# Per-half completion semaphores for the attention-output reload in a hand-synchronised transformer layer

A Trainium2 kernel in raw Bass, reviewed for correctness before it was run.

## The reference

~~~python
import numpy as np
import jax
import jax.numpy as jnp
def _softmax(x, axis=-1):
    return jax.nn.softmax(x, axis=axis)
def _gelu(x):
    return jax.nn.gelu(x, approximate=True)
def _silu(x):
    return jax.nn.silu(x)
def _sigmoid(x):
    return jax.nn.sigmoid(x)
def _layernorm(x, axis=-1, eps=1e-05):
    m = jnp.mean(x, axis=axis, keepdims=True)
    v = jnp.var(x, axis=axis, keepdims=True)
    return (x - m) / jnp.sqrt(v + eps)
def _scatter_add(tgt, idx, src, axis=0):
    return tgt.at[idx].add(src)
def _segment_sum(src, seg, n):
    return jax.ops.segment_sum(src, seg, n)
kernel_name = 'mk_seq_postln_d1_jaxref_r4_9f0d09'
def setup_inputs(seed: int=0):
    np.random.seed(seed)
    _w = jnp.asarray
    def _L0_attn_setup():
        import jax, jax.numpy as jnp
        import numpy as np
        NUM_HEADS = 16
        LORA_SCALE = 32.0 / 8.0
        ROPE_BASE = 10000.0
        def make_sincos(seq_len, dim):
            pos = jnp.arange(seq_len, dtype=jnp.float32)
            i = jnp.arange(0, dim, 2, dtype=jnp.float32) / dim
            theta = pos[:, None] / ROPE_BASE ** i[None, :]
            return (jnp.sin(theta), jnp.cos(theta))
        def apply_rope(x, sin, cos):
            x_even = x[..., 0::2]
            x_odd = x[..., 1::2]
            rot_even = x_even * cos - x_odd * sin
            rot_odd = x_even * sin + x_odd * cos
            return jnp.stack([rot_even, rot_odd], axis=-1).reshape(x.shape)
        key = jax.random.key(seed)
        ks = jax.random.split(key, 9)
        B, T, D, R = (4, 512, 256, 8)
        s = 1.0 / np.sqrt(D)
        return {'query': jax.random.normal(ks[0], (B, T, D), dtype=jnp.float32), 'wq': jax.random.normal(ks[1], (D, D), dtype=jnp.float32) * s, 'wk': jax.random.normal(ks[2], (D, D), dtype=jnp.float32) * s, 'wv': jax.random.normal(ks[3], (D, D), dtype=jnp.float32) * s, 'wo': jax.random.normal(ks[4], (D, D), dtype=jnp.float32) * s, 'Aq': jax.random.normal(ks[5], (D, R), dtype=jnp.float32) * s, 'Bq': jax.random.normal(ks[6], (R, D), dtype=jnp.float32) * 0.01, 'Av': jax.random.normal(ks[7], (D, R), dtype=jnp.float32) * s, 'Bv': jax.random.normal(ks[8], (R, D), dtype=jnp.float32) * 0.01}
    _L0_attn_in = _L0_attn_setup()
    def _L0_ffn_setup():
        import jax, jax.numpy as jnp
        import numpy as np
        D_MODEL = 256
        EXPANSION = 4
        D_HIDDEN = D_MODEL * EXPANSION
        NUM_STAGES = int(np.log2(D_HIDDEN))
        def butterfly(y, weights, dim):
            lead = y.shape[:-1]
            for stage in range(weights.shape[0]):
                s = 2 ** stage
                nb = dim // (2 * s)
                yr = y.reshape(*lead, nb, 2, s)
                a = yr[..., 0, :]
                b = yr[..., 1, :]
                w = weights[stage].reshape(nb, s, 2, 2)
                na = w[..., 0, 0] * a + w[..., 0, 1] * b
                nb2 = w[..., 1, 0] * a + w[..., 1, 1] * b
                y = jnp.stack([na, nb2], axis=-2).reshape(*lead, dim)
            return y
        key = jax.random.key(seed)
        ks = jax.random.split(key, 6)
        B, S = (4, 512)
        x = jax.random.normal(ks[0], (B, S, D_MODEL), jnp.float32)
        W_exp = jax.random.normal(ks[1], (D_MODEL, D_HIDDEN), jnp.float32) * 0.02
        b_exp = jnp.zeros((D_HIDDEN,), jnp.float32)
        up_weights = jax.random.normal(ks[2], (NUM_STAGES, D_HIDDEN // 2, 2, 2), jnp.float32) * 0.02
        up_bias = jnp.zeros((D_HIDDEN,), jnp.float32)
        down_weights = jax.random.normal(ks[3], (NUM_STAGES, D_HIDDEN // 2, 2, 2), jnp.float32) * 0.02
        W_con = jax.random.normal(ks[4], (D_HIDDEN, D_MODEL), jnp.float32) * 0.02
        b_con = jnp.zeros((D_MODEL,), jnp.float32)
        down_bias = jnp.zeros((D_MODEL,), jnp.float32)
        return dict(x=x, W_exp=W_exp, b_exp=b_exp, up_weights=up_weights, up_bias=up_bias, down_weights=down_weights, W_con=W_con, b_con=b_con, down_bias=down_bias)
    _L0_ffn_in = _L0_ffn_setup()
    _d = {'L0_attn_query': _L0_attn_in['query'], 'L0_attn_wq': _L0_attn_in['wq'], 'L0_attn_wk': _L0_attn_in['wk'], 'L0_attn_wv': _L0_attn_in['wv'], 'L0_attn_wo': _L0_attn_in['wo'], 'L0_attn_Aq': _L0_attn_in['Aq'], 'L0_attn_Bq': _L0_attn_in['Bq'], 'L0_attn_Av': _L0_attn_in['Av'], 'L0_attn_Bv': _L0_attn_in['Bv'], 'L0_ffn_W_exp': _L0_ffn_in['W_exp'], 'L0_ffn_b_exp': _L0_ffn_in['b_exp'], 'L0_ffn_up_weights': _L0_ffn_in['up_weights'], 'L0_ffn_up_bias': _L0_ffn_in['up_bias'], 'L0_ffn_down_weights': _L0_ffn_in['down_weights'], 'L0_ffn_W_con': _L0_ffn_in['W_con'], 'L0_ffn_b_con': _L0_ffn_in['b_con'], 'L0_ffn_down_bias': _L0_ffn_in['down_bias']}
    _x0 = _d['L0_attn_query']
    _d['L0_attn_query'] = jax.random.normal(jax.random.fold_in(jax.random.key(seed), 1), (16, 512, 256), dtype=_x0.dtype)
    del _x0
    return _d
def reference(L0_attn_query, L0_attn_wq, L0_attn_wk, L0_attn_wv, L0_attn_wo, L0_attn_Aq, L0_attn_Bq, L0_attn_Av, L0_attn_Bv, L0_ffn_W_exp, L0_ffn_b_exp, L0_ffn_up_weights, L0_ffn_up_bias, L0_ffn_down_weights, L0_ffn_W_con, L0_ffn_b_con, L0_ffn_down_bias):
    def _L0_attn_ref(query, wq, wk, wv, wo, Aq, Bq, Av, Bv):
        import jax, jax.numpy as jnp
        import numpy as np
        NUM_HEADS = 16
        LORA_SCALE = 32.0 / 8.0
        ROPE_BASE = 10000.0
        def make_sincos(seq_len, dim):
            pos = jnp.arange(seq_len, dtype=jnp.float32)
            i = jnp.arange(0, dim, 2, dtype=jnp.float32) / dim
            theta = pos[:, None] / ROPE_BASE ** i[None, :]
            return (jnp.sin(theta), jnp.cos(theta))
        def apply_rope(x, sin, cos):
            x_even = x[..., 0::2]
            x_odd = x[..., 1::2]
            rot_even = x_even * cos - x_odd * sin
            rot_odd = x_even * sin + x_odd * cos
            return jnp.stack([rot_even, rot_odd], axis=-1).reshape(x.shape)
        B, T, D = query.shape
        H = NUM_HEADS
        dh = D // H
        q = query @ wq + query @ Aq @ Bq * LORA_SCALE
        k = query @ wk
        v = query @ wv + query @ Av @ Bv * LORA_SCALE
        def split(x):
            return x.reshape(B, T, H, dh).transpose(0, 2, 1, 3)
        q, k, v = (split(q), split(k), split(v))
        sin, cos = make_sincos(T, dh)
        q = apply_rope(q, sin, cos)
        k = apply_rope(k, sin, cos)
        scores = jnp.einsum('bhqd,bhkd->bhqk', q, k) / jnp.sqrt(jnp.float32(dh))
        causal = jnp.triu(jnp.ones((T, T), dtype=bool), k=1)
        scores = jnp.where(causal[None, None], jnp.float32(-1000000000.0), scores)
        attn = jax.nn.softmax(scores, axis=-1)
        out = jnp.einsum('bhqk,bhkd->bhqd', attn, v)
        out = out.transpose(0, 2, 1, 3).reshape(B, T, D)
        return out @ wo
    def _L0_ffn_ref(x, W_exp, b_exp, up_weights, up_bias, down_weights, W_con, b_con, down_bias):
        import jax, jax.numpy as jnp
        import numpy as np
        D_MODEL = 256
        EXPANSION = 4
        D_HIDDEN = D_MODEL * EXPANSION
        NUM_STAGES = int(np.log2(D_HIDDEN))
        def butterfly(y, weights, dim):
            lead = y.shape[:-1]
            for stage in range(weights.shape[0]):
                s = 2 ** stage
                nb = dim // (2 * s)
                yr = y.reshape(*lead, nb, 2, s)
                a = yr[..., 0, :]
                b = yr[..., 1, :]
                w = weights[stage].reshape(nb, s, 2, 2)
                na = w[..., 0, 0] * a + w[..., 0, 1] * b
                nb2 = w[..., 1, 0] * a + w[..., 1, 1] * b
                y = jnp.stack([na, nb2], axis=-2).reshape(*lead, dim)
            return y
        h = jnp.einsum('bsd,dh->bsh', x, W_exp) + b_exp
        h = butterfly(h, up_weights, D_HIDDEN)
        h = jax.nn.gelu(h + up_bias, approximate=False)
        h = butterfly(h, down_weights, D_HIDDEN)
        y = jnp.einsum('bsh,hd->bsd', h, W_con) + b_con
        return y + down_bias
    x = L0_attn_query
    x = _layernorm(x + _L0_attn_ref(x, L0_attn_wq, L0_attn_wk, L0_attn_wv, L0_attn_wo, L0_attn_Aq, L0_attn_Bq, L0_attn_Av, L0_attn_Bv), axis=-1)
    x = _layernorm(x + _L0_ffn_ref(x, L0_ffn_W_exp, L0_ffn_b_exp, L0_ffn_up_weights, L0_ffn_up_bias, L0_ffn_down_weights, L0_ffn_W_con, L0_ffn_b_con, L0_ffn_down_bias), axis=-1)
    return x
_drawn_inputs = setup_inputs
def setup_inputs(seed=0):
    import zlib
    import numpy as np
    out = dict(_drawn_inputs(seed))
    spreads = {'L0_ffn_b_exp': (0.0, 0.1),
     'L0_ffn_up_bias': (0.0, 0.1),
     'L0_ffn_b_con': (0.0, 0.1),
     'L0_ffn_down_bias': (0.0, 0.1)}
    factors = {'L0_attn_Aq': 3.421, 'L0_attn_Bq': 3.472, 'L0_attn_Av': 3.265, 'L0_attn_Bv': 3.17}
    for name, (base, spread) in spreads.items():
        noise = np.random.default_rng([zlib.crc32(name.encode()), seed]).standard_normal(out[name].shape)
        drawn = base * np.exp(spread * noise) if base else spread * noise
        out[name] = jnp.asarray(drawn.astype(out[name].dtype))
    for name, factor in factors.items():
        out[name] = (out[name] * factor).astype(out[name].dtype)
    return out
~~~

## The kernel before

This version failed with a semaphore race:

~~~text
SemaphoreRace: Pool (I-7884) waits for semaphore $111 oc_in >= 464, which can be met by SP (I-876) (incremented it to 464) and also by SP (I-891) (incremented it to 480): on hardware the wait may pass after either.
~~~

Parts that the change does not touch are left out, as marked.

~~~python
import concourse.bass as bass
from concourse import mybir
from contextlib import ExitStack
FP32 = mybir.dt.float32
BF16 = mybir.dt.bfloat16
F32R = mybir.dt.float32r
ALU = mybir.AluOpType
ACT = mybir.ActivationFunctionType
AX = mybir.AxisListType
B, T, D = 16, 512, 256
H, DH = 16, 16
HID = 1024
P = 128
NT = T // P
KD = D // P
NHT = HID // P
GH = 4
NG = H // GH
UG = 5
NU = NG * UG
LEAD = 8
R = 8
HP = H // 2
GP = GH // 2
ROWS = P // 2
NK = 3 * DH
NM = 2
EPS = 1e-5
LORA = 4.0
SCALE = 0.25
STAGES_IN = 7
STAGES_X = 3
NPAIR = HID // 2
DMA = 16
def spread(when, kind, first, per):
    return [(when, first + k, kind, sum(per[:k]), c) for k, c in enumerate(per)]
SETUP_UNITS = (
# ... lines 38 to 42 left out
LATE = ("SMOC", "RCP", "REC", "RB", "ON", "XRES", "WO", "LNS", "LNA", "LNB", "XT", "W1", "GE", "W2", "W2B", "W2E",
# ... lines 44 to 188 left out
ST_BANK = [m % 4 for m in range(2 * NU)]
ST_BEFORE = [max(k - 2 * NU * (k >= m) for k in range(2 * NU) if ST_BANK[k] == ST_BANK[m])
             for m in range(2 * NU)]
PER = {"PV": NG, "QK": 4, "V": 2, "MT": NG, "WO": 2, "XT": KD, "W1": NHT, "W2": NT, "UM": NHT, "UT": 4, "DM": NHT}
SHARED = [(kind, b - 5, n) for kind, b, n in steps(5, True) if kind in PER]
BANK = {(kind, n): k % 2 for k, (kind, _, n) in enumerate(SHARED)}
BANK.update({(kind, n): n % 2 for kind in ("UM", "UT", "DM") for n in range(PER[kind])})
BANK.update({(kind, n): BANK["W2", n] for kind in ("W2B", "W2E") for n in range(NT)})
BANK.update({("OE", n): BANK["PV", n] for n in range(NG)})
def layer(nc, xT_d, x_d, wqk_d, wv_d, lora_d, wo_d, wexpT_d, upin_d, dnin_d, wx_d, bx_d, wcon_d,
          bout_d, cs_d, ident_d, mask_d, out_d):
    ctx = ExitStack()
    with ctx:
        def sb(name, shape, dt=FP32):
            return ctx.enter_context(nc.sbuf_tensor(name, shape, dt))
        def pb(name, shape, dt=FP32):
            return ctx.enter_context(nc.psum_tensor(name, shape, dt))
        def sem(name):
            return ctx.enter_context(nc.semaphore(name))
        q_st = sb("q_st", [P, HP, T], F32R)
        k_st = sb("k_st", [P, HP, T], F32R)
        pT = sb("pT", [P, 2, UG, 2 * T])
        xT_hi = sb("xT_hi", [P, KD, T], F32R)
        xT_lo = sb("xT_lo", [P, KD, T], F32R)
        cs = sb("cs", [P, 2, T])
        rope_in = sb("rope_in", [P, 4, T])
        rot = sb("rot", [P, 2, 2, T])
        rot_hi = sb("rot_hi", [P, 2, 2, T], F32R)
        v_new = sb("v_new", [P, NT, D])
        v_aug = sb("v_aug", [P, NT, H, 2 * DH])
        o_raw = sb("o_raw", [P, T])
        o_c = sb("o_c", [P, 2, T])
        r_b = sb("r_b", [P, 2, T])
        s_m = sb("s_m", [64, 64])
        r_m = sb("r_m", [64, 64])
        x_res = sb("x_res", [P, NT, D])
        x1T_hi = sb("x1T_hi", [P, KD, T], F32R)
        x1T_lo = sb("x1T_lo", [P, KD, T], F32R)
        gact = sb("gact", [P, NHT, T])
        y = sb("y", [P, NT, D])
        m_raw = sb("m_raw", [P, 2, GP, NT])
        m_pad = sb("m_pad", [P, P], F32R)
        m_row = sb("m_row", [NM * GH * NT, P])
        wqk_hi = sb("wqk_hi", [P, KD, 4 * P], F32R)
        wqk_lo = sb("wqk_lo", [P, KD, 4 * P], F32R)
        wv_hi = sb("wv_hi", [P, KD, D], F32R)
        wv_lo = sb("wv_lo", [P, KD, D], F32R)
        w1_hi = sb("w1_hi", [P, KD, HID], F32R)
        w1_lo = sb("w1_lo", [P, KD, HID], F32R)
        wo = sb("wo", [P, KD, D])
        bias_out = sb("bias_out", [P, D])
        gbias = sb("gbias", [P, NHT])
        ident = sb("ident", [P, P])
        eye = sb("eye", [P, ROWS], BF16)
        maskb = sb("maskb", [P, 2, P], BF16)
        stats = sb("stats", [P, 2, NT, 6])
        mv = sb("mv", [P, 2, NT, 2])
        ve = sb("ve", [P, 2, NT])
        rstd = sb("rstd", [P, 2, NT])
        mhalf = sb("mhalf", [P, NT])
        w_x = sb("w_x", [P, 2, STAGES_X, 4, 4])
        b_x = sb("b_x", [P, 2, NHT])
        b_t = sb("b_t", [P, 2, 4])
        b_u = sb("b_u", [P, 2, 4])
        with ExitStack() as before_w2:
            win_dn = before_w2.enter_context(nc.sbuf_tensor("win_dn", [P, 2, HID], FP32))
            tmp_x = before_w2.enter_context(nc.sbuf_tensor("tmp_x", [P, 2, D], FP32))
        w2 = sb("w2", [P, NHT, D])
        ga = gact[:, :, :].rearrange("p a c -> p (a c)")
        mat = [[ga[:, (2 * k + j) * HID:(2 * k + j + 1) * HID] for j in range(2)]
               for k in range(2)]
        wqk = pT[:, 0, 0, :].rearrange("p (k c) -> p k c", k=KD)
        wv = pT[:, 0, 1, 0:KD * D].rearrange("p (k c) -> p k c", k=KD)
        lora = pT[0:R, 0, 2, :].rearrange("p (a c) -> p a c", a=4)
        mask = pT[:, 0, 3, 0:2 * P]
        b_out = pT[:, 0, 3, T:2 * T].rearrange("p (a c) -> p a c", a=2)
        o_flat = o_c[:, :, :].rearrange("p a c -> p (a c)")
        y_flat = y[:, :, :].rearrange("p a c -> p (a c)")
        win = [[o_flat, y_flat], [win_dn[:, 0, :], win_dn[:, 1, :]]]
        half_up = (y, x_res)
        tile_up = [half_up[t // 4][:, t % 4, :] for t in range(NHT)]
        tile_dn = [ga[:, t * D:(t + 1) * D] for t in range(NHT)]
        xT = r_b
        m_part = m_pad[:, 0:NM * GH * NT].rearrange("p (r a x t) -> p r a x t", r=2, a=NM, x=GP)
        ps_t = pb("ps_t", [P, 4, T])
        ps_s = pb("ps_s", [P, 2, T])
        ps_m = pb("ps_m", [P, 2, T])
        ps_lora = [ps_t[:, n, 0:D] for n in range(4)]
        qk_scr = nc.dram_tensor("qk_scr", (B, 2, 3, DH, H, T), FP32, kind="Internal").ap()
        o_scr = nc.dram_tensor("o_scr", (B, NG, P, T), FP32, kind="Internal").ap()
        m_scr = nc.dram_tensor("m_scr", (B, NG, NM * GH * NT, P), FP32, kind="Internal").ap()
        r_scr = nc.dram_tensor("r_scr", (B, 2, 8, T), FP32, kind="Internal").ap()
        xT_in = sem("xT_in")
        xres_in = [sem(f"xres{n}_in") for n in range(2)]
        st_done, exp_done, mask_done = sem("st_done"), sem("exp_done"), sem("mask_done")
        s_done, max_done, msplit = sem("s_done"), sem("max_done"), sem("msplit")
        raw_out = sem("raw_out")
        sm_in, oc_in, rcp_done, rec_out = sem("sm_in"), sem("oc_in"), sem("rcp_done"), sem("rec_out")
        rb_in, on_done = sem("rb_in"), sem("on_done")
        xh_done, xl_done, x1h_done = sem("xT_hi_done"), sem("xT_lo_done"), sem("x1T_hi_done")
        mrow_out, mrow_in = sem("mrow_out"), sem("mrow_in")
        done = {k: sem(f"{k}_done") for k in PER}
        evac = {k: sem(f"{k}_evac") for k in PER}
        evac_w1 = [sem("W1_evac_act"), sem("W1_evac_dve")]
        rope_done, high_done, low_done = sem("rope_done"), sem("rot_hi_done"), sem("rot_lo_done")
        qk_out, ones = sem("qk_out"), sem("ones")
        fill = [sem(f"fill{g}") for g in range(NG)]
        vcopy = sem("vcopy")
        st6 = [sem("ln1_stats"), sem("ln2_stats")]
        mv2 = [sem("ln1_mv"), sem("ln2_mv")]
        ve1 = [sem("ln1_ve"), sem("ln2_ve")]
        pw1 = [sem("ln1_pow"), sem("ln2_pow")]
        lnd = [sem("ln1_done"), sem("ln2_done")]
        x1b_done, gelu_done, out_sent = sem("x1b_done"), sem("gelu_done"), sem("out_sent")
        c_in, wx_in, c_ready = sem("c_in"), sem("wx_in"), sem("c_ready")
        w_in = [sem("wqk_in"), sem("wv_in")]
        lo_in, cs_in, wz_in = sem("lora_in"), sem("cos_in"), sem("w_con_in")
        we_in = [sem(f"w_exp{k}_in") for k in range(2)]
        lora_mm, lora_add = sem("lora_mm"), sem("lora_add")
        win_in = [[sem(f"{w}_w{half}_in") for half in range(2)] for w in ("up", "down")]
        bf = [sem("up_stage"), sem("down_stage")]
        bx = [sem("up_cross"), sem("down_cross")]
        bt = [sem("up_products"), sem("down_products")]
        bb = sem("bias_stage")
        w_hi, w_lo = sem("w_hi"), sem("w_lo")
        w1h_done = sem("w1_hi_done")
        pool_c = sem("pool_c")
        passed = {nc.sync: sem("sp_passed"), nc.vector: sem("dve_passed"), nc.gpsimd: sem("pool_passed")}
        FILLN = 4 * DMA
        QKN = 6 * DMA
        N_WX = 2
        block = ctx.enter_context(nc.Block())
        def each(eng, one):
            for i in (-1, 0, 1, 2, 3):
                for s in steps(i, True):
                    one(s)
            with eng.Fori(4, B - 1) as i:
                for s in steps(i, False):
                    one(s)
            for s in steps(B - 1, True) + drain():
                one(s)
        def rotates_on(b):
            return nc.vector if isinstance(b, int) and b == 0 else nc.gpsimd
        def rotate(eng, b, n):
            eng.wait_ge(evac["QK"], 4 * b + 2 * n + 2)
            if n == 0:
                wait(eng, qk_out, QKN * b)
            eng.tensor_tensor(rot[:, n, 0, :], rope_in[:, 0, :], rope_in[:, 2, :], ALU.subtract)
            eng.tensor_tensor(rot[:, n, 1, :], rope_in[:, 1, :], rope_in[:, 3, :], ALU.add)\
                .then_inc(rope_done, 1)
        def rot_low(eng, b, n):
            eng.wait_ge(high_done, 2 * b + n + 1)
            eng.tensor_tensor(rot[:, n, :, :], rot[:, n, :, :], rot_hi[:, n, :, :].bitcast(FP32),
                              ALU.subtract).then_inc(low_done, 1)
        def x_low(eng, b):
            eng.wait_ge(xh_done, b + 1)
            eng.tensor_tensor(xT_lo[:, :, :], xT[:, :, :], xT_hi[:, :, :].bitcast(FP32),
                              ALU.subtract).then_inc(xl_done, 1)
        def wait(eng, s, value):
            if isinstance(value, int) and value <= 0:
                return
            eng.wait_ge(s, value)
        def hold(eng, s, value):
            if isinstance(value, int):
                wait(eng, s, value)
            else:
                eng.wait_ge(s, value)
                eng.sem_inc(passed[eng], 1)
        @block.sync
        def _(sp):
            sp.dma_start(lora, lora_d).then_inc(lo_in, DMA)
            sp.dma_start(xT[:, :, :], xT_d[0, :, :].rearrange("(k p) t -> p k t", p=P))\
              .then_inc(xT_in, DMA)
            sp.dma_start(cs[:, :, :], cs_d).then_inc(cs_in, DMA)
            sp.dma_start(ident[:, :], ident_d).then_inc(c_in, DMA)
            sp.dma_start(mask, mask_d).then_inc(c_in, DMA)
            sp.dma_start(wo[:, :, :], wo_d.rearrange("(k p) c -> p k c", p=P)).then_inc(c_in, DMA)
            sp.dma_start(w_x[:, :, :, :, :], wx_d).then_inc(wx_in, DMA)
            sp.dma_start(b_x[:, :, :], bx_d).then_inc(wx_in, DMA)
            sp.dma_start(b_out, bout_d.partition_broadcast(P)).then_inc(c_in, DMA)
            def one(step):
                kind, b, n = step
                if kind == "XTL":
                    hold(sp, xl_done, b)
                    hold(sp, on_done, 2 * b - 6)
                    sp.dma_start(xT[:, :, :], xT_d[b, :, :].rearrange("(k p) t -> p k t", p=P))\
                      .then_inc(xT_in, DMA)
                elif kind == "XRES":
                    hold(sp, x1b_done, 2 * b - 1 + n)
                    if isinstance(b, int) and b == 0:
                        sp.wait_ge(done["UT"], 4)
                    rows = x_d[b, 2 * n * P:2 * (n + 1) * P, :]
                    sp.dma_start(x_res[:, 2 * n:2 * n + 2, :], rows.rearrange("(a p) c -> p a c", p=P))\
                      .then_inc(xres_in[n], DMA)
                elif kind == "EL":
                    sp.wait_ge(bf[0], STAGES_IN - 1)
                    sp.dma_start(half_up[n][:, :, :],
                                 wexpT_d[n * NPAIR:(n + 1) * NPAIR, :].rearrange("(b p) c -> p b c", p=P))\
                      .then_inc(we_in[n], DMA)
                elif kind == "ZL":
                    sp.wait_ge(done["UM"], NHT)
                    sp.dma_start(ga[:, 0:NHT * D].rearrange("p (b c) -> p b c", b=NHT),
                                 wcon_d.rearrange("(b p) c -> p b c", p=P)).then_inc(wz_in, DMA)
                elif kind == "QKH":
                    hold(sp, high_done, 2 * b + n + 1)
                    for slot in (0, n + 1):
                        sp.dma_start(qk_scr[b, n, slot, :, :, :].rearrange("(e i) h t -> (i h) e t", i=8),
                                     rot_hi[:, n, :, :].bitcast(FP32)).then_inc(qk_out, DMA)
                elif kind == "QKL":
                    hold(sp, low_done, 2 * b + n + 1)
                    sp.dma_start(qk_scr[b, n, 2 - n, :, :, :].rearrange("(e i) h t -> (i h) e t", i=8),
                                 rot[:, n, :, :]).then_inc(qk_out, DMA)
                elif kind == "FILL":
                    if isinstance(b, int) and b == 0:
                        sp.wait_ge(ones, 1)
                    hold(sp, qk_out, QKN * (b + 1))
                    hold(sp, st_done, 2 * (NU * (b - 1) + UG * (n + 1)))
                    pairs = slice(GP * n, GP * n + GP)
                    for r in range(2):
                        rows = slice(ROWS * r, ROWS * r + NK)
                        heads = slice(HP * r + GP * n, HP * r + GP * n + GP)
                        for side, dst in enumerate((q_st, k_st)):
                            sp.dma_start(dst[rows, pairs, :].bitcast(FP32),
                                         qk_scr[b, side, :, :, heads, :].rearrange("a i h t -> (a i) h t"))\
                              .then_inc(fill[n], DMA)
                elif kind == "MOUT":
                    hold(sp, evac["MT"], NG * b + n + 1)
                    sp.dma_start(m_scr[b, n, :, :], m_row[:, :]).then_inc(mrow_out, DMA)
                elif kind == "MROW":
                    hold(sp, mrow_out, DMA * (NG * b + n + 1))
                    for r in range(2):
                        sp.dma_start(q_st[ROWS * r + NK:ROWS * r + NK + NM, GP * n:GP * n + GP, :].bitcast(FP32),
                                     m_scr[b, n, GH * NT * r:GH * NT * (r + 1), :]
                                     .rearrange("(a x t) q -> a x (t q)", a=NM, x=GP)).then_inc(mrow_in, DMA)
                elif kind == "RAW":
                    hold(sp, evac["PV"], NG * b + n + 1)
                    sp.dma_start(o_scr[b, n, :, :], o_raw[:, :]).then_inc(raw_out, DMA)
                elif kind == "SMOC":
                    hold(sp, raw_out, DMA * (NG * b + 2 * n + 2))
                    hold(sp, done["WO"], 2 * b)
                    hold(sp, rcp_done, 2 * b + n)
                    both = o_scr[b, 2 * n:2 * n + 2, :, :].rearrange("g (h r) t -> (g h) r t", h=GH)
                    sp.dma_start(s_m[:, :], both[:, DH, :].rearrange("h (c t) -> h c t", c=8))\
                      .then_inc(sm_in, DMA)
                    sp.dma_start(o_c[:, n, :], both[:, 0:DH, :]).then_inc(oc_in, DMA)
                elif kind == "REC":
                    hold(sp, rcp_done, 2 * b + n + 1)
                    sp.dma_start(r_scr[b, n, :, :].rearrange("h (c t) -> (h c) t", c=8), r_m[:, :])\
                      .then_inc(rec_out, DMA)
                elif kind == "RB":
                    hold(sp, rec_out, DMA * (2 * b + n + 1))
                    hold(sp, on_done, 2 * b)
                    if n == 0:
                        hold(sp, xl_done, min(b + 4, B + 1) if isinstance(b, int) else b + 4)
                    sp.dma_start(r_b[:, n, :],
                                 r_scr[b, n, :, :].unsqueeze(1).broadcast_to([8, DH, T]))\
                      .then_inc(rb_in, DMA)
                elif kind == "OUT":
                    hold(sp, lnd[1], 2 * (b + 1))
                    sp.dma_start(out_d[b, :, :].rearrange("(a p) c -> p a c", p=P), y[:, :, :])\
                      .then_inc(out_sent, DMA)
            each(sp, one)
            sp.wait_ge(out_sent, DMA * B)
        @block.tensor
        def _(pe):
            pe.wait_ge(lo_in, DMA)
            for n in range(2 * KD):
                w, k = n // KD, n % KD
                pe.matmul(ps_lora[n], lora[:, w, k * P:(k + 1) * P], lora[:, 2 + w, :],
                          start=True, stop=True).then_inc(lora_mm, 1)
            pe.wait_ge(lora_add, KD)
            pe.wait_ge(w_lo, 1)
            def mm3(out, w, x):
                n = len(w[0])
                for j, (a, c) in enumerate(((0, 0), (0, 1), (1, 0))):
                    for k in range(n):
                        mm = pe.matmul(out, w[a][k], x[c][k], start=(j == 0 and k == 0),
                                       stop=(j == 2 and k == n - 1))
                return mm
            last = [None, None]
            def evacuated(kind, b, n):
                if kind == "W1":
                    wait(pe, evac_w1[n % 2], NHT // 2 * b + n // 2 + 1)
                else:
                    wait(pe, evac[kind], PER[kind] * b + n + 1)
            def one(step):
                kind, b, n = step
                pm = ps_m[:, BANK[kind, n], :] if (kind, n) in BANK else None
                if kind in PER:
                    if last[BANK[kind, n]]:
                        evacuated(*last[BANK[kind, n]])
                    last[BANK[kind, n]] = step
                if kind == "QK":
                    pe.wait_ge(xl_done, b + 1)
                    mm = mm3(pm,
                             [[w[:, k, n * P:(n + 1) * P] for k in range(KD)] for w in (wqk_hi, wqk_lo)],
                             [[x[:, k, :] for k in range(KD)] for x in (xT_hi, xT_lo)])
                    mm.then_inc(done["QK"], 1)
                elif kind == "V":
                    if isinstance(b, int) and b == 0:
                        pe.wait_ge(lora_add, 2 * KD)
                        pe.wait_ge(w_lo, 2)
                    for j in range(2):
                        ts = slice((2 * n + j) * P, (2 * n + j + 1) * P)
                        mm = mm3(pm[:, j * D:(j + 1) * D],
                                 [[x[:, k, ts] for k in range(KD)] for x in (xT_hi, xT_lo)],
                                 [[w[:, k, :] for k in range(KD)] for w in (wv_hi, wv_lo)])
                    mm.then_inc(done["V"], 1)
                elif kind == "S":
                    g, u = n // UG, n % UG
                    if u == 0:
                        pe.wait_ge(fill[g], FILLN * (b + 1))
                    wait(pe, max_done, 2 * (NU * b + n))
                    def s_mm(r, off, x, qt, start):
                        rows, pr = slice(ROWS * r, ROWS * r + NK), GP * g + x
                        return pe.matmul(ps_s[:, r, off:off + (qt + 1) * P],
                                         q_st[rows, pr, qt * P:(qt + 1) * P],
                                         k_st[rows, pr, 0:(qt + 1) * P], start=start, stop=False,
                                         skip_group_check=True)
                    if u == GH:
                        for x in range(GP):
                            for r in range(2):
                                s_mm(r, 2 * P * x, x, 1, x == 0)
                    elif u % 2 == 0:
                        for r in range(2):
                            s_mm(r, 0, u // 2, 3, True)
                    else:
                        for r in range(2):
                            s_mm(r, 0, u // 2, 2, True)
                        for r in range(2):
                            s_mm(r, 3 * P, u // 2, 0, False)
                    for half in range(2):
                        for r in range(2):
                            rows = slice(ROWS * r, ROWS * (r + 1))
                            if u < GH and u % 2 == 0:
# ... lines 524 to 573 left out
                elif kind == "WO":
                    pe.wait_ge(on_done, 2 * b + 2)
                    for j in range(2):
                        t = 2 * n + j
                        for k in range(KD):
                            mm = pe.matmul(pm[:, j * D:(j + 1) * D], o_c[:, k, t * P:(t + 1) * P],
                                           wo[:, k, :], start=(k == 0), stop=(k == KD - 1))
                    mm.then_inc(done["WO"], 1)
# ... lines 582 to 639 left out
        def _(act):
# ... lines 641 to 651 left out
            def one(step):
# ... lines 653 to 673 left out
                elif kind == "VC":
                    wait(act, done["PV"], NG * b)
                    act.wait_ge(evac["V"], 2 * b + 2)
                    act.wait_ge(pool_c, 1)
                    act.activation(v_aug[:, :, :, 0:DH],
                                   v_new[:, :, :].rearrange("p a (h d) -> p a h d", h=H), ACT.Copy)\
                       .then_inc(vcopy, 1)
# ... lines 681 to 728 left out
        def _(dve):
# ... lines 730 to 755 left out
            def one(step):
# ... lines 757 to 800 left out
                elif kind == "RCP":
                    dve.wait_ge(sm_in, DMA * (2 * b + n + 1))
                    wait(dve, rec_out, DMA * (2 * b + n))
                    dve.reciprocal(r_m[:, :], s_m[:, :]).then_inc(rcp_done, 1)
                elif kind == "WO":
                    dve.wait_ge(done["WO"], 2 * b + n + 1)
# ... lines 807 to 822 left out
                    for t in (2 * half, 2 * half + 1):
                        ins = dve.bn_stats(stats[:, ln, t, :], src[:, t, :])
                    ins.then_inc(st6[ln], 1)
                elif kind == "LNA":
                    hold(dve, st6[n], 2 * b + 2)
                    for t in range(NT):
                        ins = dve.bn_aggr(mv[:, n, t, :], stats[:, n, t, :])
                    ins.then_inc(mv2[n], 1)
                    dve.wait_ge(mv2[n], b + 1)
                    dve.tensor_scalar(ve[:, n, :], mv[:, n, :, 1], EPS, None, ALU.add)\
                       .then_inc(ve1[n], 1)
                elif kind == "LNB":
                    ln, half = n // 2, n % 2
                    src = (x_res, y)[ln]
                    dve.wait_ge(pw1[ln], b + 1)
                    for t in (2 * half, 2 * half + 1):
                        ins = dve.tensor_scalar(src[:, t, :], src[:, t, :], mv[:, ln, t, 0:1],
                                                rstd[:, ln, t:t + 1], ALU.subtract, ALU.mult)
                    ins.then_inc(lnd[ln], 1)
                elif kind == "BU":
                    butterfly_in(dve, 0, n + 1, mat[0], win[0], win_in[0], bf[0])
                elif kind == "UT":
                    k, half = n // 2, n % 2
                    cols = slice(T * half, T * (half + 1))
                    dve.wait_ge(w1h_done, n + 1)
                    dve.tensor_tensor(w1_lo[:, k, cols], pm, w1_hi[:, k, cols].bitcast(FP32),
                                      ALU.subtract).then_inc(evac["UT"], 1)
                elif kind in ("XU", "XD"):
                    k = int(kind == "XD")
                    first, second, st, p = pair((tile_up, tile_dn)[k], k, n)
                    dve.wait_ge(bt[k], 2 * (n + 1))
                    for x, tile in enumerate((first, second)):
                        dve.scalar_tensor_tensor(out=tile, in0=tile, scalar=w_x[:, k, st, 3 * x, p:p + 1],
                                                 in1=tmp_x[:, x, :], op0=ALU.mult, op1=ALU.add)\
                           .then_inc(bx[k], 1)
                elif kind == "XB":
                    dve.wait_ge(bb, NHT)
                    c = NHT
                    for st in range(STAGES_X):
                        pairs = b_x[:, 0, :].rearrange("p (n x k) -> p n x k", x=2, k=2 ** st)
                        for half in range(2):
                            for x in range(2):
                                w = w_x[:, 0, st, 2 * half + x, :].rearrange("p (n k) -> p n k", k=2 ** st)
                                o = b_t[:, half, :] if x == 0 else b_u[:, half, :]
                                dve.tensor_tensor(o.rearrange("p (n k) -> p n k", k=2 ** st),
                                                  pairs[:, :, x, :], w, ALU.mult).then_inc(bb, 1)
                                c += 1
                        dve.wait_ge(bb, c)
                        for half in range(2):
                            dve.tensor_tensor(pairs[:, :, half, :],
                                              b_t[:, half, :].rearrange("p (n k) -> p n k", k=2 ** st),
                                              b_u[:, half, :].rearrange("p (n k) -> p n k", k=2 ** st),
                                              ALU.add).then_inc(bb, 1)
                            c += 1
                        dve.wait_ge(bb, c)
                    dve.tensor_tensor(gbias[:, :], b_x[:, 1, :], b_x[:, 0, :], ALU.add).then_inc(c_ready, 1)
                    dve.wait_ge(c_ready, 4)
            each(dve, one)
        @block.gpsimd
        def _(pool):
            pool.memset(mhalf[:, :], -0.5)
            pool.memset(k_st[:, :, :].bitcast(FP32), 1.0).then_inc(ones, 1)
            pool.memset(v_aug[:, :, :, :], 1.0).then_inc(pool_c, 1)
            for half, cols in enumerate((slice(0, HID - NHT * 2), slice(HID - NHT * 2, 2 * HID - NHT * 2))):
                pool.dma_start(win[1][half][:, 0:cols.stop - cols.start], dnin_d[:, cols])\
                    .then_inc(win_in[1][half], DMA)
            def one(step):
                kind, b, n = step
                if kind == "SEL":
                    g, u = n // UG, n % UG
                    hold(pool, exp_done, 2 * (NU * b + n + 1))
                    if u == GH:
                        v = pT[:, g % 2, u, :].rearrange("p (a c) -> p a c", a=GH)[:, :, 0:P]
                        pattern = [[0, GH], [1, P]]
                    elif u % 2 == 0:
                        v = pT[:, g % 2, u:u + 2, 0:P]
                        pattern = [[0, 2], [1, P]]
                    else:
                        v = pT[:, g % 2, u - 1:u + 1, T:T + 2 * P].rearrange("p x (a c) -> p x a c", a=2)
                        pattern = [[0, 2], [0, 2], [1, P]]
                    pool.affine_select(out=v, in_=v, compare_op=ALU.is_ge, fill=0.0, base=0, pattern=pattern,
                                       channel_multiplier=-1).then_inc(mask_done, 1)
                elif kind == "LOW":
                    rot_low(pool, b, n)
                elif kind == "XLO":
                    x_low(pool, b)
                elif kind == "ROPE" and rotates_on(b) == nc.gpsimd:
                    rotate(pool, b, n)
                elif kind == "ON":
                    pool.wait_ge(rb_in, DMA * (2 * b + n + 1))
                    pool.wait_ge(oc_in, DMA * (2 * b + n + 1))
                    pool.tensor_tensor(o_c[:, n, :], o_c[:, n, :], r_b[:, n, :], ALU.mult)\
                        .then_inc(on_done, 1)
                elif kind == "LNA":
                    pool.wait_ge(ve1[n], b + 1)
                    pool.tensor_tensor(rstd[:, n, :], ve[:, n, :], mhalf[:, :], ALU.pow)\
                        .then_inc(pw1[n], 1)
                elif kind == "BIAS":
                    pool.wait_ge(done["XT"], KD * (b + 1))
                    pool.wait_ge(c_ready, 3)
                    wait(pool, out_sent, DMA * b)
                    half = slice(2 * n, 2 * n + 2)
                    pool.tensor_tensor(y[:, half, :], x_res[:, half, :],
                                       bias_out[:, :].unsqueeze(1).broadcast_to([P, 2, D]), ALU.add)\
                        .then_inc(x1b_done, 1)
                elif kind == "BD":
                    butterfly_in(pool, 1, n + 1, mat[1], win[1], win_in[1], bf[1])
            each(pool, one)
def butterfly_in(eng, which, m, mat, w, w_in, count):
    size = NHT * 2 ** m
    def table(st):
        if st == STAGES_IN - 1:
            return w[1][:, 0:2 * NHT * 2 ** st]
        return w[0][:, NHT * (2 ** (st + 1) - 2):NHT * (2 ** (st + 2) - 2)]
    if m == 1:
        eng.wait_ge(w_in[0], DMA)
        paths = table(0)
    else:
        eng.wait_ge(count, m - 1)
        paths = mat[(m - 1) % 2][:, 0:size]
    if m == STAGES_IN - 1:
        eng.wait_ge(w_in[1], DMA)
    if which == 0:
        k = 2 ** m
        dst, wv = (x.rearrange("p (t o k) -> p t o k", t=NHT, o=2)
                   for x in (mat[m % 2][:, 0:2 * size], table(m)))
        src = paths.rearrange("p (t k) -> p t k", t=NHT).unsqueeze(2).broadcast_to([P, NHT, 2, k])
    else:
        dst, wv = (x.rearrange("p (k o) -> p k o", o=2) for x in (mat[m % 2][:, 0:2 * size], table(m)))
        src = paths.unsqueeze(2).broadcast_to([P, size, 2])
    eng.tensor_tensor(dst, src, wv, ALU.mult).then_inc(count, 1)
def pair(tiles, k, n):
    st, p = (n // 4, STAGES_X - 1 - n // 4)[k], n % 4
    size = 2 ** st
    a = (p // size) * 2 * size + p % size
    return tiles[a], tiles[a + size], st, p
def kernel(**inputs):
    import numpy as np
    import concourse.bacc as bacc
    from concourse.bass_utils import run_bass_kernel_spmd as run
    def inp(name):
        return np.asarray(inputs["L0_" + name])
    x = inp("attn_query")
    xT = np.zeros((B + 1, D, T), x.dtype)
    xT[:B] = x.transpose(0, 2, 1)
    pair, head = np.meshgrid(np.arange(DH // 2), np.arange(H), indexing="ij")
    even = (((head % HP) * 2 + head // HP) * DH + 2 * pair).ravel()
    eo = np.concatenate([even, even + 1])
    wqk = np.concatenate([inp("attn_wq")[:, eo], inp("attn_wk")[:, eo]], axis=1)
    def stage_weights(w, turned):
        w = w.reshape(w.shape[0], NPAIR, 4).transpose(0, 2, 1)
        return w[:, [0, 2, 1, 3]] if turned else w
    up, down = stage_weights(inp("ffn_up_weights"), False), stage_weights(inp("ffn_down_weights"), True)
    def path_tables(raw, turned):
        out = []
        for st in (range(STAGES_IN) if not turned else reversed(range(STAGES_IN))):
            low, high = 2 ** st, 2 ** (STAGES_IN - 1 - st)
            w = raw[st].reshape(NHT, high, low, 2, 2)
            if turned:
                w = np.broadcast_to(w.transpose(3, 2, 0, 1, 4), (high, 2, low, NHT, high, 2))
            else:
                w = np.broadcast_to(w.transpose(1, 4, 0, 3, 2)[:, :, None], (high, 2, low, NHT, 2, low))
            out.append(w.reshape(P, -1))
        return np.concatenate(out, axis=1)
    def across(w):
        return w[STAGES_IN:].reshape(STAGES_X, 4, 4, P).transpose(3, 0, 1, 2)
    i = np.arange(0, DH, 2, dtype=np.float32) / DH
    theta = np.arange(T, dtype=np.float32)[:, None] / np.float32(10000.0) ** i[None, :]
    theta = np.repeat(theta.T.astype(np.float64), H, axis=0)
    col = np.arange(P)[:, None] % ROWS + ROWS * np.arange(2)
    tri = np.where(col[:, :, None] > np.arange(P), np.float32(-1e30), np.float32(0))
    arrays = {
        "xT": xT,
        "x": x,
        "wqk": wqk,
        "wv": inp("attn_wv"),
        "lora": np.stack([inp("attn_Aq").T, inp("attn_Av").T, inp("attn_Bq")[:, eo], inp("attn_Bv")], axis=1),
        "wo": inp("attn_wo"),
        "wexpT": inp("ffn_W_exp").T,
        "upin": path_tables(inp("ffn_up_weights"), False),
        "dnin": path_tables(inp("ffn_down_weights"), True),
# ... lines 1004 to 1013 left out
    for name in arrays:
        arrays[name] = np.ascontiguousarray(arrays[name])
        a = arrays[name]
        args.append(nc.dram_tensor(f"in_{name}", a.shape, mybir.dt.from_np(a.dtype), kind="ExternalInput").ap())
    args.append(nc.dram_tensor("out_0", (B, T, D), FP32, kind="ExternalOutput").ap())
# ... lines 1019 to 1022 left out
~~~

## The change

The kernel normalises attention output in two halves per batch. It reloads raw head outputs from `o_scr` into `o_c[:, n, :]`, broadcasts the reciprocal sums into `r_b[:, n, :]`, and multiplies the two on the Pool engine. The change gives each half its own load semaphore, `oc_in[0]` and `oc_in[1]`. The Pool wait for one half then counts only that half's loads, one per batch.

~~~diff
--- before.py
+++ after.py
@@ -282,9 +282,10 @@
         xres_in = [sem(f"xres{n}_in") for n in range(2)]
         st_done, exp_done, mask_done = sem("st_done"), sem("exp_done"), sem("mask_done")
         s_done, max_done, msplit = sem("s_done"), sem("max_done"), sem("msplit")
         raw_out = sem("raw_out")
-        sm_in, oc_in, rcp_done, rec_out = sem("sm_in"), sem("oc_in"), sem("rcp_done"), sem("rec_out")
+        sm_in, rcp_done, rec_out = sem("sm_in"), sem("rcp_done"), sem("rec_out")
+        oc_in = [sem(f"oc{n}_in") for n in range(2)]
         rb_in, on_done = sem("rb_in"), sem("on_done")
         xh_done, xl_done, x1h_done = sem("xT_hi_done"), sem("xT_lo_done"), sem("x1T_hi_done")
         mrow_out, mrow_in = sem("mrow_out"), sem("mrow_in")
         done = {k: sem(f"{k}_done") for k in PER}
@@ -429,9 +430,9 @@
                     hold(sp, rcp_done, 2 * b + n)
                     both = o_scr[b, 2 * n:2 * n + 2, :, :].rearrange("g (h r) t -> (g h) r t", h=GH)
                     sp.dma_start(s_m[:, :], both[:, DH, :].rearrange("h (c t) -> h c t", c=8))\
                       .then_inc(sm_in, DMA)
-                    sp.dma_start(o_c[:, n, :], both[:, 0:DH, :]).then_inc(oc_in, DMA)
+                    sp.dma_start(o_c[:, n, :], both[:, 0:DH, :]).then_inc(oc_in[n], DMA)
                 elif kind == "REC":
                     hold(sp, rcp_done, 2 * b + n + 1)
                     sp.dma_start(r_scr[b, n, :, :].rearrange("h (c t) -> (h c) t", c=8), r_m[:, :])\
                       .then_inc(rec_out, DMA)
@@ -909,9 +910,9 @@
                 elif kind == "ROPE" and rotates_on(b) == nc.gpsimd:
                     rotate(pool, b, n)
                 elif kind == "ON":
                     pool.wait_ge(rb_in, DMA * (2 * b + n + 1))
-                    pool.wait_ge(oc_in, DMA * (2 * b + n + 1))
+                    pool.wait_ge(oc_in[n], DMA * (b + 1))
                     pool.tensor_tensor(o_c[:, n, :], o_c[:, n, :], r_b[:, n, :], ALU.mult)\
                         .then_inc(on_done, 1)
                 elif kind == "LNA":
                     pool.wait_ge(ve1[n], b + 1)
~~~

## The check

The check is the build for the chip, then a run in the instruction-level simulator with its race detector on. The run must end, and the outputs must be finite and agree with the reference within bounds. The ways it can end:

A. it passes
B. a data race: two accesses to the same memory (SBUF, PSUM or DRAM) that nothing orders, a PSUM bank conflict among them
C. a semaphore race: a wait that different increments can meet, or an increment or clear that is not ordered with a wait and can change what the wait sees
D. deadlock or hang: instructions wait on each other for ever, whether the build finds the cycle, the simulator stops, or the run times out
E. NaN or inf turns up in an output or on the way
F. wrong values: finite, but they differ from the reference by more than the check allows
G. a read of memory that was never written or still holds another tile's data, or an access out of bounds
H. the build refuses the kernel: no space, an operand or instruction that the hardware rules do not allow, or a check of the builder such as low-precision accumulation
I. the chip stops the program with an error

## The review, before the run

**The changed semaphore.** `SMOC` now signals `oc_in[n]`, and `ON` waits `oc_in[n] >= DMA * (b + 1)`. Each half gets one DMA per batch, so for b = 14 the wait is 240 and for b = 15 it is 256. The counts match over all 16 batches, through the unrolled trips, the loop and the drain.

The next increment of `oc_in[n]` comes from `SMOC` of batch b+1. That step first holds `done["WO"] >= 2 * (b + 1)`. `WO` on the tensor engine waits `on_done >= 2 * b + 2`, and both `ON` steps precede that. So no later load can meet an earlier wait, and the reported race is closed. The same chain protects the bytes of `o_c` against being overwritten early.

**Other names.** `oc_in` appears in the shown code only at its definition, in `SMOC` and in `ON`, and all three were changed. One more semaphore is harmless: `oc_in` was $111, and roughly a hundred are declared in all.

**Neighbours in the same chain.**
- `sm_in`: the second `SMOC` of a batch holds `rcp_done >= 2b + 1`. `RCP` 0 gives that only after its `sm_in` wait, so it is ordered. The same hold protects the single `s_m` buffer.
- `rec_out`: `RCP` 1 waits `rec_out >= DMA * (2b + 1)` before `REC` 1 can be released. This is ordered, and `r_m` is safe.
- `raw_out`: earlier batches ran clean.
- `r_scr` and `o_scr` have a separate region per batch, so nothing is reused.
- `r_b` shares storage with `xT`. `RB` 0 holds `xl_done`, and `XTL` holds `on_done >= 2 * b - 6`.

**Least trusted place: `rb_in`.** It has the shape that `oc_in` had. Both halves' `RB` DMAs do `.then_inc(rb_in, DMA)`, and `ON` waits `pool.wait_ge(rb_in, DMA * (2 * b + n + 1))`.

For b = 15, `ON` 0 waits for 496. `RB` 0 brings the count to 496 and `RB` 1 brings it to 512. `RB` 1 must therefore be ordered after either the completion of `RB` 0 or the passing of that Pool wait.

What `RB` 1 holds on is `rec_out >= 512` and `on_done >= 30`. The first goes back through `REC` 1, `RCP` 1, `SMOC` 1 and `RCP` 0. The second concerns batch 14. Neither passes through `ON` 0 of this batch, and only `ON` ever waits on `rb_in`. Issue from SP in program order does not help. The Trainium skill's DMA page says DMA completion is not FIFO per issuing engine, and that two DMAs in flight on one semaphore can satisfy the earlier wait too soon.

The earlier report fits this picture. `oc_in` ran clean until 464, which is b = 14, n = 0. By the loop structure that falls in the last unrolled trip, where work for batch 16 is missing. Before that, later-batch steps such as `QKL` on `low_done` or `FILL` on `st_done` probably gave SP an incidental edge from Pool.

In `drain()` batch 15 has no following attention work, so such an edge is even less likely. `WO`, layer norm and `BIAS` of batch 15 all follow both `ON` steps and cannot supply it. The old run stopped before `RB` 1 of batch 14 need have been judged, so its silence about `rb_in` proves nothing for the tail.

A pass would need an edge hidden in the omitted schedule, or a detector that flags only increments already landed when the wait executes.

**Rest.** No shape, layout, dtype or arithmetic changes. With the counts matched, a deadlock would need a new wait cycle, and the new wait is no stronger than the old one was meant to be. Numerics of the full run have not been seen, so a little doubt remains.

Chances: A 27%, B 4%, C 61%, D 2%, E 1%, F 3%, G 1%, H 1%, I 0%.

Forecast: C

## The result

The version failed with a semaphore race.

~~~text
SemaphoreRace: SP (I-929) increments semaphore 115:rb_in from 496 to 512 and is not ordered after Pool (I-7915)'s wait for it >= 496, which can be met by SP (I-920) (incremented it to 496) and also by this update: on hardware the wait may pass after either.
~~~

## The repair

A later version passed the same check. Against the failing version:

~~~diff
--- before.py
+++ after.py
@@ -279,19 +279,19 @@
         m_scr = nc.dram_tensor("m_scr", (B, NG, NM * GH * NT, P), FP32, kind="Internal").ap()
         r_scr = nc.dram_tensor("r_scr", (B, 2, 8, T), FP32, kind="Internal").ap()
         xT_in = sem("xT_in")
         xres_in = [sem(f"xres{n}_in") for n in range(2)]
         st_done, exp_done, mask_done = sem("st_done"), sem("exp_done"), sem("mask_done")
         s_done, max_done, msplit = sem("s_done"), sem("max_done"), sem("msplit")
         raw_out = sem("raw_out")
         sm_in, rcp_done, rec_out = sem("sm_in"), sem("rcp_done"), sem("rec_out")
         oc_in = [sem(f"oc{n}_in") for n in range(2)]
-        rb_in, on_done = sem("rb_in"), sem("on_done")
+        rb_in, on_done = [sem(f"rb{n}_in") for n in range(2)], sem("on_done")
         xh_done, xl_done, x1h_done = sem("xT_hi_done"), sem("xT_lo_done"), sem("x1T_hi_done")
         mrow_out, mrow_in = sem("mrow_out"), sem("mrow_in")
         done = {k: sem(f"{k}_done") for k in PER}
         evac = {k: sem(f"{k}_evac") for k in PER}
         evac_w1 = [sem("W1_evac_act"), sem("W1_evac_dve")]
         rope_done, high_done, low_done = sem("rope_done"), sem("rot_hi_done"), sem("rot_lo_done")
         qk_out, ones = sem("qk_out"), sem("ones")
         fill = [sem(f"fill{g}") for g in range(NG)]
         vcopy = sem("vcopy")
@@ -437,19 +437,19 @@
                     sp.dma_start(r_scr[b, n, :, :].rearrange("h (c t) -> (h c) t", c=8), r_m[:, :])\
                       .then_inc(rec_out, DMA)
                 elif kind == "RB":
                     hold(sp, rec_out, DMA * (2 * b + n + 1))
                     hold(sp, on_done, 2 * b)
                     if n == 0:
                         hold(sp, xl_done, min(b + 4, B + 1) if isinstance(b, int) else b + 4)
                     sp.dma_start(r_b[:, n, :],
                                  r_scr[b, n, :, :].unsqueeze(1).broadcast_to([8, DH, T]))\
-                      .then_inc(rb_in, DMA)
+                      .then_inc(rb_in[n], DMA)
                 elif kind == "OUT":
                     hold(sp, lnd[1], 2 * (b + 1))
                     sp.dma_start(out_d[b, :, :].rearrange("(a p) c -> p a c", p=P), y[:, :, :])\
                       .then_inc(out_sent, DMA)
             each(sp, one)
             sp.wait_ge(out_sent, DMA * B)
         @block.tensor
         def _(pe):
             pe.wait_ge(lo_in, DMA)
@@ -904,19 +904,19 @@
                     pool.affine_select(out=v, in_=v, compare_op=ALU.is_ge, fill=0.0, base=0, pattern=pattern,
                                        channel_multiplier=-1).then_inc(mask_done, 1)
                 elif kind == "LOW":
                     rot_low(pool, b, n)
                 elif kind == "XLO":
                     x_low(pool, b)
                 elif kind == "ROPE" and rotates_on(b) == nc.gpsimd:
                     rotate(pool, b, n)
                 elif kind == "ON":
-                    pool.wait_ge(rb_in, DMA * (2 * b + n + 1))
+                    pool.wait_ge(rb_in[n], DMA * (b + 1))
                     pool.wait_ge(oc_in[n], DMA * (b + 1))
                     pool.tensor_tensor(o_c[:, n, :], o_c[:, n, :], r_b[:, n, :], ALU.mult)\
                         .then_inc(on_done, 1)
                 elif kind == "LNA":
                     pool.wait_ge(ve1[n], b + 1)
                     pool.tensor_tensor(rstd[:, n, :], ve[:, n, :], mhalf[:, :], ALU.pow)\
                         .then_inc(pw1[n], 1)
                 elif kind == "BIAS":
                     pool.wait_ge(done["XT"], KD * (b + 1))
~~~

## Why

**The lines.** Both halves of `RB` signal one semaphore, `.then_inc(rb_in, DMA)`, and Pool waits with `pool.wait_ge(rb_in, DMA * (2 * b + n + 1))`. The wait for half 0 is meant to be met by that half's load and no later one. In the last batch nothing keeps half 1's load from adding to the same count before that wait has passed.

**The arithmetic.** There are 16 batches with two `RB` loads each, so 32 loads of 16, and the final value is 512. A wait for 496 means 2b + n + 1 = 31, so b = 15 and n = 0. Pool (I-7915) therefore holds the wait of `ON` half 0 in the last batch. SP (I-929), raising 496 to 512, is the 32nd load. SP (I-920), which reached 496, is the 31st.

**Why nothing orders them.** In that batch `RB` 1 holds `rec_out >= 512` and `on_done >= 30`.
- The `on_done` value is reached by the two `ON` steps of each of batches 0 to 14. It says nothing about `ON` 0 of batch 15.
- `rec_out` leads back through `REC` 1, `RCP` 1 (which waits `sm_in` and `rec_out`), `SMOC` 1 and `RCP` 0. None of these waits on `on_done` of this batch.
- SP never waits on `rb_in` in the code shown, so no wait on `RB` 0's own count gates `RB` 1 either.

The two loads write different halves of `r_b`. The complaint is therefore about the count and not about overlapping bytes.

**Relation to the change.** The `rb_in` lines were already there before the change. The change cured the same pattern on `oc_in`: the wait for 464 was b = 14, n = 0. The `oc_in` lines are the same in the version that passes and have no part in this failure.

**The repair.** It changes three lines: the declaration, which becomes a list, the `RB` increment on `rb_in[n]`, and the wait `pool.wait_ge(rb_in[n], DMA * (b + 1))`. Each semaphore now receives one load per batch.

The next increment of `rb_in[n]` is `RB` of batch b + 1, which holds `on_done >= 2 * (b + 1)`. That needs both `ON` steps of batch b, and each comes after its own wait. The order thus follows from explicit waits in every batch, so this is a cure and does not merely silence the check. The passing run supports it. No line of the repair is unrelated.

**Not settled.** The schedule is left out. The evidence does not show why `oc_in` was reported at batch 14 and `rb_in` only at batch 15. An incidental path from Pool to SP in earlier batches is a fair guess but is not shown. It also does not show whether the earlier version would have reached this fault next.

## On a chip

It likely does no harm in this kernel. By the Trainium skill's page on DMA bandwidth and descriptors, a load's 16 increments do not all arrive together, and two loads in flight on one semaphore can satisfy the earlier wait before its data has landed. Only such an overlap could make `ON` 0 multiply by old contents in part or all of `r_b[:, 0, :]`. This needs `RB` 1 to be issued while `RB` 0 is still landing, but `RB` 1 holds `rec_out >= 512`, the full count of `REC` 1, which SP issues after `RB` 0, and by the same page each DMA engine's increment lands after all its earlier writes.

## The review in hindsight

The review was right about the cause, the batch and both values. The deciding step was to look past the corrected semaphore at its neighbour: "It has the shape that `oc_in` had." It then listed what `RB` 1 holds on and found that "Neither passes through `ON` 0 of this batch."

That finding was right, but one branch was left unwalked, which the review's remark on "an edge hidden in the omitted schedule" allowed for. The `rec_out` chain also contains `SMOC` 1's hold on `raw_out`, and `RAW` holds `evac["PV"]`. If the value product depends on Pool's `SEL` masking, that branch reaches Pool. It would order `RB` 1 if a needed `SEL` came after `ON` 0 in Pool's program. The review did not follow this branch. The schedule that decides it is left out, and the run shows that no such edge existed in batch 15.

The doubt that the detector might flag "only increments already landed when the wait executes" is answered by the message. It reports the later increment as not ordered after the wait.

## What to carry to other kernels

When a race on one semaphore is cured by splitting it per buffer half, look for every other semaphore with the same pair of producers and the same running count, and split or order each one whose next increment is not already ordered after the wait or after the increments that the wait counts. For each wait, name the next increment of that semaphore and find what places it after this wait or after the increments that the wait counts. Do this for the last trips as well: both reports here fell in batches 14 and 15 of 16. Issue order on one DMA queue does not supply that order, as the Trainium skill's page on DMA bandwidth and descriptors states.
